# Rescheduled chunk loop of the DLRM tower: lookup, pick, selection and ScalarE copy steps moved within each 24-step body

A Trainium2 kernel in raw Bass, reviewed for correctness before it was run.

## The reference

~~~python
import numpy as np
import jax
import jax.numpy as jnp
def _softmax(x, axis=-1):
    return jax.nn.softmax(x, axis=axis)
def _gelu(x):
    return jax.nn.gelu(x, approximate=True)
def _silu(x):
    return jax.nn.silu(x)
def _sigmoid(x):
    return jax.nn.sigmoid(x)
def _layernorm(x, axis=-1, eps=1e-05):
    m = jnp.mean(x, axis=axis, keepdims=True)
    v = jnp.var(x, axis=axis, keepdims=True)
    return (x - m) / jnp.sqrt(v + eps)
def _scatter_add(tgt, idx, src, axis=0):
    return tgt.at[idx].add(src)
def _segment_sum(src, seg, n):
    return jax.ops.segment_sum(src, seg, n)
kernel_name = 'mk_dlrm_tower_d1_rec_r8_83852e'
def setup_inputs(seed: int=0):
    np.random.seed(seed)
    _w = jnp.asarray
    def _rec_inputs():
        import jax
        import jax.numpy as jnp
        _tk = jax.random.key(seed)
        dense_ctx = jax.random.normal(jax.random.fold_in(_tk, 190), (2048, 16), jnp.float32)
        ids = jnp.stack([jax.random.randint(jax.random.fold_in(_tk, 200 + f), (2048,), 0, v, jnp.int32) for f, v in enumerate([125000, 1000, 1250, 1000, 125000, 125000, 1250, 12500, 12500, 12500, 1000, 1250, 1000, 12500, 12500, 1250, 1000, 12500, 1250, 1000, 1000, 1000, 1250, 1000, 1000, 12500, 1250, 1000, 1000, 1000, 1000, 1000, 1000, 1000, 1250, 12500, 1000, 1000, 1000])], axis=1)
        tbl_0 = 0.05 * jax.random.normal(jax.random.fold_in(_tk, 500 + 0), (125000, 64), jnp.float32)
        tbl_1 = 0.05 * jax.random.normal(jax.random.fold_in(_tk, 500 + 1), (1000, 64), jnp.float32)
        tbl_2 = 0.05 * jax.random.normal(jax.random.fold_in(_tk, 500 + 2), (1250, 64), jnp.float32)
        tbl_3 = 0.05 * jax.random.normal(jax.random.fold_in(_tk, 500 + 3), (1000, 64), jnp.float32)
        tbl_4 = 0.05 * jax.random.normal(jax.random.fold_in(_tk, 500 + 4), (125000, 64), jnp.float32)
        tbl_5 = 0.05 * jax.random.normal(jax.random.fold_in(_tk, 500 + 5), (125000, 64), jnp.float32)
        tbl_6 = 0.05 * jax.random.normal(jax.random.fold_in(_tk, 500 + 6), (1250, 64), jnp.float32)
        tbl_7 = 0.05 * jax.random.normal(jax.random.fold_in(_tk, 500 + 7), (12500, 64), jnp.float32)
        tbl_8 = 0.05 * jax.random.normal(jax.random.fold_in(_tk, 500 + 8), (12500, 64), jnp.float32)
        tbl_9 = 0.05 * jax.random.normal(jax.random.fold_in(_tk, 500 + 9), (12500, 64), jnp.float32)
        tbl_10 = 0.05 * jax.random.normal(jax.random.fold_in(_tk, 500 + 10), (1000, 64), jnp.float32)
        tbl_11 = 0.05 * jax.random.normal(jax.random.fold_in(_tk, 500 + 11), (1250, 64), jnp.float32)
        tbl_12 = 0.05 * jax.random.normal(jax.random.fold_in(_tk, 500 + 12), (1000, 64), jnp.float32)
        tbl_13 = 0.05 * jax.random.normal(jax.random.fold_in(_tk, 500 + 13), (12500, 64), jnp.float32)
        tbl_14 = 0.05 * jax.random.normal(jax.random.fold_in(_tk, 500 + 14), (12500, 64), jnp.float32)
        tbl_15 = 0.05 * jax.random.normal(jax.random.fold_in(_tk, 500 + 15), (1250, 64), jnp.float32)
        tbl_16 = 0.05 * jax.random.normal(jax.random.fold_in(_tk, 500 + 16), (1000, 64), jnp.float32)
        tbl_17 = 0.05 * jax.random.normal(jax.random.fold_in(_tk, 500 + 17), (12500, 64), jnp.float32)
        tbl_18 = 0.05 * jax.random.normal(jax.random.fold_in(_tk, 500 + 18), (1250, 64), jnp.float32)
        tbl_19 = 0.05 * jax.random.normal(jax.random.fold_in(_tk, 500 + 19), (1000, 64), jnp.float32)
        tbl_20 = 0.05 * jax.random.normal(jax.random.fold_in(_tk, 500 + 20), (1000, 64), jnp.float32)
        tbl_21 = 0.05 * jax.random.normal(jax.random.fold_in(_tk, 500 + 21), (1000, 64), jnp.float32)
        tbl_22 = 0.05 * jax.random.normal(jax.random.fold_in(_tk, 500 + 22), (1250, 64), jnp.float32)
        tbl_23 = 0.05 * jax.random.normal(jax.random.fold_in(_tk, 500 + 23), (1000, 64), jnp.float32)
        tbl_24 = 0.05 * jax.random.normal(jax.random.fold_in(_tk, 500 + 24), (1000, 64), jnp.float32)
        tbl_25 = 0.05 * jax.random.normal(jax.random.fold_in(_tk, 500 + 25), (12500, 64), jnp.float32)
        tbl_26 = 0.05 * jax.random.normal(jax.random.fold_in(_tk, 500 + 26), (1250, 64), jnp.float32)
        tbl_27 = 0.05 * jax.random.normal(jax.random.fold_in(_tk, 500 + 27), (1000, 64), jnp.float32)
        tbl_28 = 0.05 * jax.random.normal(jax.random.fold_in(_tk, 500 + 28), (1000, 64), jnp.float32)
        tbl_29 = 0.05 * jax.random.normal(jax.random.fold_in(_tk, 500 + 29), (1000, 64), jnp.float32)
        tbl_30 = 0.05 * jax.random.normal(jax.random.fold_in(_tk, 500 + 30), (1000, 64), jnp.float32)
        tbl_31 = 0.05 * jax.random.normal(jax.random.fold_in(_tk, 500 + 31), (1000, 64), jnp.float32)
        tbl_32 = 0.05 * jax.random.normal(jax.random.fold_in(_tk, 500 + 32), (1000, 64), jnp.float32)
        tbl_33 = 0.05 * jax.random.normal(jax.random.fold_in(_tk, 500 + 33), (1000, 64), jnp.float32)
        tbl_34 = 0.05 * jax.random.normal(jax.random.fold_in(_tk, 500 + 34), (1250, 64), jnp.float32)
        tbl_35 = 0.05 * jax.random.normal(jax.random.fold_in(_tk, 500 + 35), (12500, 64), jnp.float32)
        tbl_36 = 0.05 * jax.random.normal(jax.random.fold_in(_tk, 500 + 36), (1000, 64), jnp.float32)
        tbl_37 = 0.05 * jax.random.normal(jax.random.fold_in(_tk, 500 + 37), (1000, 64), jnp.float32)
        tbl_38 = 0.05 * jax.random.normal(jax.random.fold_in(_tk, 500 + 38), (1000, 64), jnp.float32)
        _rk = jax.random.fold_in(_tk, 7)
        W_top1 = 0.0363456 * jax.random.normal(jax.random.fold_in(_tk, 801), (757, 512), jnp.float32)
        W_top2 = 0.0441942 * jax.random.normal(jax.random.fold_in(_tk, 802), (512, 256), jnp.float32)
        W_top3 = 0.0625 * jax.random.normal(jax.random.fold_in(_tk, 803), (256, 1), jnp.float32)
        b_top1 = jnp.zeros((512,), jnp.float32)
        b_top2 = jnp.zeros((256,), jnp.float32)
        return (dense_ctx, ids, tbl_0, tbl_1, tbl_2, tbl_3, tbl_4, tbl_5, tbl_6, tbl_7, tbl_8, tbl_9, tbl_10, tbl_11, tbl_12, tbl_13, tbl_14, tbl_15, tbl_16, tbl_17, tbl_18, tbl_19, tbl_20, tbl_21, tbl_22, tbl_23, tbl_24, tbl_25, tbl_26, tbl_27, tbl_28, tbl_29, tbl_30, tbl_31, tbl_32, tbl_33, tbl_34, tbl_35, tbl_36, tbl_37, tbl_38, W_top1, b_top1, W_top2, b_top2, W_top3)
    dense_ctx, ids, tbl_0, tbl_1, tbl_2, tbl_3, tbl_4, tbl_5, tbl_6, tbl_7, tbl_8, tbl_9, tbl_10, tbl_11, tbl_12, tbl_13, tbl_14, tbl_15, tbl_16, tbl_17, tbl_18, tbl_19, tbl_20, tbl_21, tbl_22, tbl_23, tbl_24, tbl_25, tbl_26, tbl_27, tbl_28, tbl_29, tbl_30, tbl_31, tbl_32, tbl_33, tbl_34, tbl_35, tbl_36, tbl_37, tbl_38, W_top1, b_top1, W_top2, b_top2, W_top3 = _rec_inputs()
    def _L0_rec_setup():
        import jax, jax.numpy as jnp
        import numpy as np
        NUM_FIELDS = 39
        _ROW, _COL = np.triu_indices(NUM_FIELDS, k=1)
        key = jax.random.key(seed)
        x = jax.random.normal(key, (2048, NUM_FIELDS, 64), dtype=jnp.float32)
        return {'x': x}
    _L0_rec_all = _L0_rec_setup()
    _L0_rec_in = {k: v for k, v in _L0_rec_all.items() if k in ()}
    del _L0_rec_all
    return {'dense_ctx': dense_ctx, 'ids': ids, 'tbl_0': tbl_0, 'tbl_1': tbl_1, 'tbl_2': tbl_2, 'tbl_3': tbl_3, 'tbl_4': tbl_4, 'tbl_5': tbl_5, 'tbl_6': tbl_6, 'tbl_7': tbl_7, 'tbl_8': tbl_8, 'tbl_9': tbl_9, 'tbl_10': tbl_10, 'tbl_11': tbl_11, 'tbl_12': tbl_12, 'tbl_13': tbl_13, 'tbl_14': tbl_14, 'tbl_15': tbl_15, 'tbl_16': tbl_16, 'tbl_17': tbl_17, 'tbl_18': tbl_18, 'tbl_19': tbl_19, 'tbl_20': tbl_20, 'tbl_21': tbl_21, 'tbl_22': tbl_22, 'tbl_23': tbl_23, 'tbl_24': tbl_24, 'tbl_25': tbl_25, 'tbl_26': tbl_26, 'tbl_27': tbl_27, 'tbl_28': tbl_28, 'tbl_29': tbl_29, 'tbl_30': tbl_30, 'tbl_31': tbl_31, 'tbl_32': tbl_32, 'tbl_33': tbl_33, 'tbl_34': tbl_34, 'tbl_35': tbl_35, 'tbl_36': tbl_36, 'tbl_37': tbl_37, 'tbl_38': tbl_38, 'W_top1': W_top1, 'b_top1': b_top1, 'W_top2': W_top2, 'b_top2': b_top2, 'W_top3': W_top3}
def reference(dense_ctx, ids, tbl_0, tbl_1, tbl_2, tbl_3, tbl_4, tbl_5, tbl_6, tbl_7, tbl_8, tbl_9, tbl_10, tbl_11, tbl_12, tbl_13, tbl_14, tbl_15, tbl_16, tbl_17, tbl_18, tbl_19, tbl_20, tbl_21, tbl_22, tbl_23, tbl_24, tbl_25, tbl_26, tbl_27, tbl_28, tbl_29, tbl_30, tbl_31, tbl_32, tbl_33, tbl_34, tbl_35, tbl_36, tbl_37, tbl_38, W_top1, b_top1, W_top2, b_top2, W_top3):
    import jax
    import jax.numpy as jnp
    def _L0_rec_ref(x):
        import jax, jax.numpy as jnp
        import numpy as np
        NUM_FIELDS = 39
        _ROW, _COL = np.triu_indices(NUM_FIELDS, k=1)
        s = jnp.sum(x, axis=-1)
        return s[:, _ROW] * s[:, _COL]
    e = jnp.stack([tbl_0[ids[:, 0]], tbl_1[ids[:, 1]], tbl_2[ids[:, 2]], tbl_3[ids[:, 3]], tbl_4[ids[:, 4]], tbl_5[ids[:, 5]], tbl_6[ids[:, 6]], tbl_7[ids[:, 7]], tbl_8[ids[:, 8]], tbl_9[ids[:, 9]], tbl_10[ids[:, 10]], tbl_11[ids[:, 11]], tbl_12[ids[:, 12]], tbl_13[ids[:, 13]], tbl_14[ids[:, 14]], tbl_15[ids[:, 15]], tbl_16[ids[:, 16]], tbl_17[ids[:, 17]], tbl_18[ids[:, 18]], tbl_19[ids[:, 19]], tbl_20[ids[:, 20]], tbl_21[ids[:, 21]], tbl_22[ids[:, 22]], tbl_23[ids[:, 23]], tbl_24[ids[:, 24]], tbl_25[ids[:, 25]], tbl_26[ids[:, 26]], tbl_27[ids[:, 27]], tbl_28[ids[:, 28]], tbl_29[ids[:, 29]], tbl_30[ids[:, 30]], tbl_31[ids[:, 31]], tbl_32[ids[:, 32]], tbl_33[ids[:, 33]], tbl_34[ids[:, 34]], tbl_35[ids[:, 35]], tbl_36[ids[:, 36]], tbl_37[ids[:, 37]], tbl_38[ids[:, 38]]], axis=1)
    z = _L0_rec_ref(e)
    z = z.reshape(z.shape[0], -1)
    h = jnp.concatenate([z, dense_ctx], axis=1)
    h = jnp.maximum(h @ W_top1 + b_top1, 0.0)
    h = jnp.maximum(h @ W_top2 + b_top2, 0.0)
    y = h @ W_top3
    return y
_drawn_inputs = setup_inputs
def setup_inputs(seed=0):
    import zlib
    import numpy as np
    out = dict(_drawn_inputs(seed))
    spreads = {'b_top1': (0.0, 0.1), 'b_top2': (0.0, 0.1)}
    factors = {}
    for name, (base, spread) in spreads.items():
        noise = np.random.default_rng([zlib.crc32(name.encode()), seed]).standard_normal(out[name].shape)
        drawn = base * np.exp(spread * noise) if base else spread * noise
        out[name] = jnp.asarray(drawn.astype(out[name].dtype))
    for name, factor in factors.items():
        out[name] = (out[name] * factor).astype(out[name].dtype)
    return out
~~~

## The kernel before

This version passed the check below.

~~~python
from contextlib import ExitStack
import concourse.bass as bass
from concourse import mybir
ALU = mybir.AluOpType
ACT = mybir.ActivationFunctionType
AX = mybir.AxisListType
F32 = mybir.dt.float32
BF16 = mybir.dt.bfloat16
F32R = mybir.dt.float32r
I32 = mybir.dt.int32
FIRST = 0
P = 128
BATCH = 2048
CHUNK = 512
CHUNKS = BATCH // CHUNK
TILES = CHUNK // P
DIM = 64
FIELDS = 39
DENSE = 16
VOCAB = [125000, 1000, 1250, 1000, 125000, 125000, 1250, 12500, 12500, 12500, 1000, 1250, 1000, 12500, 12500,
         1250, 1000, 12500, 1250, 1000, 1000, 1000, 1250, 1000, 1000, 12500, 1250, 1000, 1000, 1000, 1000,
         1000, 1000, 1000, 1250, 12500, 1000, 1000, 1000]
SHELVES = 125
SPLIT = 112
W8, W10, WMID = 8, 10, 100
F8 = [f for f in range(FIELDS) if VOCAB[f] == SHELVES * W8]
F10 = [f for f in range(FIELDS) if VOCAB[f] == SHELVES * W10]
EARLY = F8 + F10
LARGE = [f for f in range(FIELDS) if VOCAB[f] > SHELVES * WMID]
MIDDLE = [f for f in range(FIELDS) if VOCAB[f] == SHELVES * WMID]
NMID = 3
LATE = LARGE + MIDDLE
ORDER = EARLY + LATE
NE, NL = len(EARLY), len(LATE)
NFETCH = NL - NMID
NHOT = NE + NMID
LANE = 32
PER_GROUP = P // LANE
GROUPS = NE // PER_GROUP
GROUP_W = [W8 if ORDER[g * PER_GROUP] in F8 else W10 for g in range(GROUPS)]
G8 = GROUP_W.count(W8)
BATCHES = [(0, 3), (3, G8), (G8, GROUPS)]
PARTS = 3
RE, RL = PARTS * NE, PARTS * NL
PIECE = 25
PIECES = WMID // PIECE
STAGES = 4
PAIRS = FIELDS * (FIELDS - 1) // 2
EARLY_PAIRS = NE * (NE - 1) // 2
KCH = 6
KROWS = [P, P, EARLY_PAIRS - 2 * P, P, P, PAIRS - EARLY_PAIRS + DENSE - 2 * P]
H1, H2 = 512, 256
M1, M2 = H1 // P, H2 // P
ROUND = 12582912.0
QR_ROWS = CHUNKS * NHOT
C_PART, C_J8, C_J10, C_INV, C_OFF, C_NEGW = range(6)
O_SUM = 0
O_E1 = O_SUM + GROUPS * RE
O_E2 = O_E1 + KCH * P
O_L1 = O_E2 + 3 * P
O_L2 = O_L1 + P
O_ID = O_L2 + 3 * P
O_SLOT = O_ID + P
NCONST = O_SLOT + WMID
MID_STEPS = [1, 3, 5, 7]
GROUP_STEPS = [8, 9, 10, 12, 13, 14, 16]
SUM_STEPS = GROUP_STEPS[1:] + [17]
ROW_STEPS = [0, 2, 4]
PIECE_STEP = 17
ZRING = 3
def build_tower(nc, ids_rows, ids_cols, dense_t, tab8, tab10, late_tables, w1, w2, columns, fconst, bconst, out):
    assert EARLY_PAIRS <= 3 * P and sum(KROWS) == w1.shape[0] and QR_ROWS <= P
    with ExitStack() as ctx:
        def sb(name, shape, dt):
            return ctx.enter_context(nc.sbuf_tensor(name, shape, dt))
        def ps(name):
            return ctx.enter_context(nc.psum_tensor(name, [P, CHUNK], F32))
        def sem(name):
            return ctx.enter_context(nc.semaphore(name))
        shelf_dram = nc.dram_tensor("shelf_scratch", (CHUNKS, NHOT, CHUNK), BF16, kind="Internal").ap()
        slot_dram = nc.dram_tensor("slot_scratch", (CHUNKS, NHOT, CHUNK), BF16, kind="Internal").ap()
        fc = sb("fc", [P, 6], F32)
        bc = sb("bc", [P, NCONST], BF16)
        shelf_h = sb("shelf_h", [QR_ROWS, CHUNK], BF16)
        slot_h = sb("slot_h", [QR_ROWS, CHUNK], BF16)
        idc = sb("idc", [P, CHUNKS * TILES * NL], I32)
        idx = sb("idx", [P, TILES, NL], I32)
        mid_shelf = sb("mid_shelf", [P, CHUNKS * TILES, NMID], F32)
        mid_slot = sb("mid_slot", [P, CHUNKS * TILES * NMID], F32)
        stage = sb("stage", [P, STAGES, PER_GROUP * W10 * DIM], F32)
        tsum = sb("tsum", [P, NE, W10], F32)
        trest = sb("trest", [P, NE, W10], F32)
        tparts = sb("tparts", [P, NE, LANE], BF16)
        msum = sb("msum", [P, NMID, WMID], F32)
        mrest = sb("mrest", [P, NMID, WMID], F32)
        mparts = sb("mparts", [P, NMID, PARTS, WMID], BF16)
        shelf_b = sb("shelf_b", [P, NHOT, CHUNK], BF16)
        slot_b = sb("slot_b", [P, GROUPS, CHUNK], BF16)
        onehot = sb("onehot", [P, NHOT, CHUNK], BF16)
        picked = sb("picked", [P, GROUPS, CHUNK], BF16)
        mid_picked = sb("mid_picked", [P, NMID, WMID], F32)
        rows = sb("rows", [P, TILES, NL, DIM], F32)
        rsum = sb("rsum", [P, TILES, NL], F32)
        rrest = sb("rrest", [P, 2, TILES, NL], F32)
        rparts = sb("rparts", [P, TILES, PARTS, NL], BF16)
        s_early = sb("s_early", [RE, CHUNK], BF16)
        s_late = sb("s_late", [RL, CHUNK], BF16)
        factor = sb("factor", [P, CHUNK], F32)
        z = sb("z", [P, CHUNK], F32)
        idr = factor[0:QR_ROWS, :].bitcast(I32)
        shelf_f = z[0:QR_ROWS, :]
        z_hi = sb("z_hi", [P, ZRING, CHUNK], F32R)
        z_lo = sb("z_lo", [P, ZRING, CHUNK], F32R)
        dense = sb("dense", [DENSE, CHUNK], F32)
        w1_hi = sb("w1_hi", [P, KCH, H1], F32R)
        w1_lo = sb("w1_lo", [P, KCH, H1], F32R)
        w2_sb = sb("w2_sb", [P, M1, H2], F32)
        cols = sb("cols", [P, 2 * M2 + M1], F32)
        w3_sb, b1_sb, b2_sb = cols[:, 0:M2], cols[:, M2:M2 + M1], cols[:, M2 + M1:]
        hidden = sb("hidden", [P, M1 + M2, CHUNK], F32)
        w1_raw = hidden
        h1, h2 = hidden[:, 0:M1, :], hidden[:, M1:, :]
        y_sb = sb("y_sb", [1, CHUNK], F32)
        look = ps("look")
        early = ps("early")
        pa = ps("pa")
        pb = ps("pb")
        ph = [ps(f"ph{m}") for m in range(M1)]
        FIRST_BANKS = [look, ph[3]]
        SPREAD_BANKS = ph[0:3]
        sum_w = bc[:, O_SUM:O_E1].rearrange("p (g s) -> p g s", g=GROUPS)
        ident = bc[:, O_ID:O_ID + P]
        slots = bc[:, O_SLOT:NCONST]
        ids_in = sem("ids_in")
        consts_in = sem("consts_in")
        bconst_in = sem("bconst_in")
        idc_in = sem("idc_in")
        dense_in = sem("dense_in")
        w1_in = sem("w1_in")
        w2_in = sem("w2_in")
        w1_rounded = sem("w1_rounded")
        w1_split = sem("w1_split")
        stage_in = [sem(f"stage_in{i}") for i in range(STAGES)]
        stage_summed = sem("stage_summed")
        shelf_calc = sem("shelf_calc")
        shelf_spread = sem("shelf_spread")
        shelf_copied = sem("shelf_copied")
        shelf_ready = sem("shelf_ready")
        slot_ready = sem("slot_ready")
        mid_calc = sem("mid_calc")
        scratch_shelf = sem("scratch_shelf")
        scratch_slot = sem("scratch_slot")
        shelf_in = [sem(f"shelf_in{g}") for g in range(GROUPS + 1)]
        slot_in = [sem(f"slot_in{n}") for n in range(PER_GROUP)]
        zeroed = sem("zeroed")
        table_split = sem("table_split")
        tparts_ready = sem("tparts_ready")
        mid_split = sem("mid_split")
        mparts_ready = sem("mparts_ready")
        onehot_ready = sem("onehot_ready")
        mid_onehot_ready = sem("mid_onehot_ready")
        looked_up = sem("looked_up")
        picked_ready = sem("picked_ready")
        mid_looked_up = sem("mid_looked_up")
        mid_ready = sem("mid_ready")
        idx_ready = sem("idx_ready")
        rows_in = [sem(f"rows_in{t}") for t in range(TILES)]
        rows_summed = [sem(f"rows_summed{t}") for t in range(TILES)]
        row_split = sem("row_split")
        rparts_ready = sem("rparts_ready")
        early_acc = sem("early_acc")
        early_ready = sem("early_ready")
        late_acc = sem("late_acc")
        late_ready = sem("late_ready")
        selected = sem("selected")
        factor_ready = sem("factor_ready")
        z_product = sem("z_product")
        dense_placed = sem("dense_placed")
        z_hi_ready = sem("z_hi_ready")
        z_lo_ready = sem("z_lo_ready")
        h1_acc = sem("h1_acc")
        h1_ready = sem("h1_ready")
        h2_acc = sem("h2_acc")
        h2_ready = sem("h2_ready")
        y_acc = sem("y_acc")
        y_ready = sem("y_ready")
        y_out = sem("y_out")
        block = ctx.enter_context(nc.Block())
        @block.sync
        def _(sp):
            sp.dma_start(idr[:, :], ids_rows).then_inc(ids_in, 16)
            sp.dma_start(fc[:, :], fconst).then_inc(consts_in, 16)
            def to_stage(use, n, src):
                if use >= STAGES:
                    sp.wait_ge(stage_summed, use - STAGES + 1)
                for a, b in ((0, SPLIT), (SPLIT, SHELVES)):
                    sp.dma_start(stage[a:b, use % STAGES, 0:n], src[a:b, :]).then_inc(stage_in[use % STAGES], 16)
            def load_group(g):
                n = PER_GROUP * GROUP_W[g] * DIM
                to_stage(g, n, tab8[:, g * n:(g + 1) * n] if g < G8 else tab10[:, (g - G8) * n:(g - G8 + 1) * n])
            def load_shelves(c, first, last):
                for g in range(first, last):
                    a, b = g * PER_GROUP, min((g + 1) * PER_GROUP, NHOT)
                    sp.dma_start(shelf_b[:, a:b, :],
                                 shelf_dram[bass.ds(c, 1), a:b, :].rearrange("c f n -> c (f n)").partition_broadcast(P)
                                 ).then_inc(shelf_in[g], 16)
            def load_slots(c):
                for lane in range(PER_GROUP):
                    sp.dma_start(slot_b[lane * LANE:(lane + 1) * LANE, :, :],
                                 slot_dram[bass.ds(c, 1), 0:NE, :].rearrange("c (g l) n -> l c g n", l=PER_GROUP)[lane]
                                 .partition_broadcast(LANE)).then_inc(slot_in[lane], 16)
            load_group(0)
            load_group(1)
            sp.wait_ge(slot_ready, 1)
            sp.dma_start(slot_dram.rearrange("c f n -> (c f) n"), slot_h[:, :]).then_inc(scratch_slot, 16)
            load_group(2)
            load_group(3)
            sp.dma_start(shelf_dram.rearrange("c f n -> (c f) n"), shelf_h[:, :]).then_inc(scratch_shelf, 16)
            sp.wait_ge(scratch_slot, 16)
            load_slots(0)
            for g in range(STAGES, GROUPS):
                load_group(g)
            a = 0
            for k in range(KCH):
                for r0, r1 in ((0, SPLIT), (SPLIT, KROWS[k])):
                    sp.dma_start(w1_raw[r0:r1, k, :], w1[a + r0:a + r1, :]).then_inc(w1_in, 16)
                a += KROWS[k]
            sp.dma_start(w2_sb[:, :, :], w2.rearrange("(k p) n -> p k n", p=P)).then_inc(w2_in, 16)
            sp.wait_ge(scratch_shelf, 16)
            sp.wait_ge(onehot_ready, GROUPS)
            load_shelves(1, 0, GROUPS + 1)
            for i in range(NMID):
                for q in range(PIECES):
                    src = late_tables[NFETCH + i].rearrange("(q r) d -> q (r d)", q=SHELVES)
                    to_stage(GROUPS + i * PIECES + q, PIECE * DIM, src[:, q * PIECE * DIM:(q + 1) * PIECE * DIM])
                if i == 0:
                    sp.wait_ge(picked_ready, GROUPS)
                    load_slots(1)
            with sp.Fori(2, CHUNKS) as c:
                sp.wait_ge(onehot_ready, c * GROUPS)
                load_shelves(c, 0, GROUPS)
                sp.wait_ge(mid_onehot_ready, c - 1)
                load_shelves(c, GROUPS, GROUPS + 1)
                sp.wait_ge(picked_ready, c * GROUPS)
                load_slots(c)
        @block.gpsimd
        def _(pool):
            pool.dma_start(idc[:, :], ids_cols).then_inc(idc_in, 16)
            pool.wait_ge(idc_in, 16)
            def fetch(c, t, fields):
                pool.tensor_copy(idx[:, t, 0:fields], idc[:, bass.ds((c * TILES + t) * NL, fields)]
                                 ).then_inc(idx_ready, 1)
                pool.wait_ge(idx_ready, c * TILES + t + 1)
                pool.nop(nofuse=True)
                for k in range(fields):
                    pool.indirect_dma_start(rows[:, t, k, :], None, late_tables[k],
                                            bass.IndirectOffsetOnAxis(ap=idx[:, t, k:k + 1], axis=0)
                                            ).then_inc(rows_in[t], 16)
            for t in range(TILES):
                fetch(0, t, NL)
            with pool.Fori(1, CHUNKS) as c:
                for t in range(TILES):
                    pool.wait_ge(rows_summed[t], c)
                    fetch(c, t, NFETCH)
        def rows_landed(c, first):
            return 16 * NL if first else 16 * NL + 16 * NFETCH * c
        @block.vector
        def _(dve):
            dve.wait_ge(ids_in, 16)
            dve.wait_ge(consts_in, 16)
            dve.tensor_scalar(shelf_f[:, :], idr[:, :], fc[0:QR_ROWS, C_INV:C_INV + 1],
                              fc[0:QR_ROWS, C_OFF:C_OFF + 1], ALU.mult, ALU.add).then_inc(shelf_calc, 1)
            dve.wait_ge(shelf_calc, 1)
            dve.tensor_scalar(shelf_h[:, :], shelf_f[:, :], ROUND, ROUND, ALU.add,
                              ALU.subtract).then_inc(shelf_ready, 1)
            dve.wait_ge(shelf_ready, 1)
            dve.scalar_tensor_tensor(out=slot_h[:, :], in0=shelf_h[:, :], scalar=fc[0:QR_ROWS, C_NEGW:C_NEGW + 1],
                                     in1=idr[:, :], op0=ALU.mult, op1=ALU.add).then_inc(slot_ready, 1)
            dve.memset(tparts[:, :, :], 0.0).then_inc(zeroed, 1)
            dve.wait_ge(idc_in, 16)
            mid_ids = idc[:, :].rearrange("p (t k) -> p t k", k=NL)[:, :, NFETCH:NL]
            dve.tensor_scalar(mid_shelf[:, :, :], mid_ids, 1.0 / WMID, 0.5 / WMID - 0.5, ALU.mult,
                              ALU.add).then_inc(mid_calc, 1)
            dve.wait_ge(mid_calc, 1)
            dve.tensor_scalar(mid_shelf[:, :, :], mid_shelf[:, :, :], ROUND, ROUND, ALU.add,
                              ALU.subtract).then_inc(mid_calc, 1)
            dve.wait_ge(mid_calc, 2)
            dve.scalar_tensor_tensor(out=mid_slot[:, :].rearrange("p (t k) -> p t k", k=NMID),
                                     in0=mid_shelf[:, :, :], scalar=-float(WMID), in1=mid_ids, op0=ALU.mult,
                                     op1=ALU.add).then_inc(mid_calc, 1)
            def split(value, rest, part, calc, base, done):
                dve.tensor_copy(part(0), value).then_inc(calc, 1)
                dve.wait_ge(calc, base + 1)
                dve.tensor_tensor(rest(0), value, part(0), ALU.subtract).then_inc(calc, 1)
                dve.wait_ge(calc, base + 2)
                dve.tensor_copy(part(1), rest(0)).then_inc(calc, 1)
                dve.wait_ge(calc, base + 3)
                dve.tensor_tensor(rest(1), rest(0), part(1), ALU.subtract).then_inc(calc, 1)
                dve.wait_ge(calc, base + 4)
                dve.tensor_copy(part(2), rest(1)).then_inc(done, 1)
            def sum_stage(use, n, o):
                dve.wait_ge(stage_in[use % STAGES], 32 * (use // STAGES + 1))
                dve.tensor_reduce(o, stage[0:SHELVES, use % STAGES, 0:n * DIM].rearrange("p (r d) -> p r d", d=DIM),
                                  AX.X, ALU.add).then_inc(stage_summed, 1)
            def onehots(c, g):
                a, b = g * PER_GROUP, min((g + 1) * PER_GROUP, NHOT)
                if c is FIRST:
                    dve.wait_ge(shelf_copied, b)
                else:
                    dve.wait_ge(shelf_in[g], 16 * c)
                dve.tensor_scalar(onehot[0:SHELVES, a:b, :], shelf_b[0:SHELVES, a:b, :],
                                  fc[0:SHELVES, C_PART:C_PART + 1], None, ALU.is_equal
                                  ).then_inc(onehot_ready if g < GROUPS else mid_onehot_ready, 1)
            def pick(c, g, bank):
                if g == 0:
                    for lane in range(PER_GROUP):
                        dve.wait_ge(slot_in[lane], 16 * (c + 1))
                dve.wait_ge(looked_up, c * GROUPS + g + 1)
                j = C_J8 if GROUP_W[g] == W8 else C_J10
                dve.scalar_tensor_tensor(out=picked[:, g, :], in0=slot_b[:, g, :], scalar=fc[:, j:j + 1],
                                         in1=bank[:, :], op0=ALU.is_equal, op1=ALU.mult).then_inc(picked_ready, 1)
            def pick_middle(c, t):
                dve.wait_ge(mid_looked_up, (c - 1) * TILES + t + 1)
                if t == 0:
                    dve.wait_ge(mid_calc, 3)
                else:
                    dve.wait_ge(mid_ready, ((c - 1) * TILES + t) * NMID)
                for i in range(NMID):
                    dve.scalar_tensor_tensor(out=mid_picked[:, i, :], in0=slots,
                                             scalar=mid_slot[:, bass.ds((c * TILES + t) * NMID + i, 1)],
                                             in1=look[:, i * WMID:(i + 1) * WMID], op0=ALU.is_equal, op1=ALU.mult,
                                             accum_out=rsum[:, t, NFETCH + i:NFETCH + i + 1]
                                             ).then_inc(mid_ready, 1)
            def sum_rows(c, t, first):
                n = NL if first else NFETCH
                dve.wait_ge(rows_in[t], rows_landed(c, first))
                dve.tensor_reduce(rsum[:, t, 0:n], rows[:, t, 0:n, :], AX.X, ALU.add).then_inc(rows_summed[t], 1)
            def split_rows(c, first):
                for t in range(TILES):
                    dve.wait_ge(rows_summed[t], c + 1)
                if not first:
                    dve.wait_ge(mid_ready, c * TILES * NMID)
                split(rsum[:, :, :], lambda i: rrest[:, i, :, :], lambda i: rparts[:, :, i, :], row_split, 4 * c,
                      rparts_ready)
            def multiply(c, k):
                if not (k == 0 and c is FIRST):
                    dve.wait_ge(z_lo_ready, c * KCH + k)
                dve.wait_ge(factor_ready, c * KCH + k + 1)
                dve.tensor_tensor(z[0:KROWS[k], :], factor[0:KROWS[k], :], pb[0:KROWS[k], :],
                                  ALU.mult).then_inc(z_product, 1)
            def remainder(c, k):
                dve.wait_ge(z_hi_ready, c * KCH + k + 1)
                dve.tensor_tensor(z_lo[0:KROWS[k], k % ZRING, :], z[0:KROWS[k], :],
                                  z_hi[0:KROWS[k], k % ZRING, :].bitcast(F32), ALU.subtract).then_inc(z_lo_ready, 1)
            for n, (a, b) in enumerate(BATCHES):
                w = GROUP_W[a]
                for g in range(a, b):
                    sum_stage(g, PER_GROUP * w, tsum[0:SHELVES, g * PER_GROUP:(g + 1) * PER_GROUP, 0:w])
                dve.wait_ge(stage_summed, b)
                if n == 0:
                    dve.wait_ge(zeroed, 1)
                fa, fb = a * PER_GROUP, b * PER_GROUP
                split(tsum[0:SHELVES, fa:fb, 0:w], lambda i: (trest, tsum)[i][0:SHELVES, fa:fb, 0:w],
                      lambda i: tparts[0:SHELVES, fa:fb, i * w:(i + 1) * w], table_split, 4 * n, tparts_ready)
                for g in range(a, b):
                    onehots(FIRST, g)
                if n > 0:
                    for g in range(*BATCHES[n - 1]):
                        pick(0, g, FIRST_BANKS[g % 2])
            for g in range(*BATCHES[-1]):
                pick(0, g, FIRST_BANKS[g % 2])
            multiply(FIRST, 0)
            for k in range(KCH):
                dve.wait_ge(w1_rounded, k + 1)
                dve.tensor_tensor(w1_lo[0:KROWS[k], k, :], w1_raw[0:KROWS[k], k, :],
                                  w1_hi[0:KROWS[k], k, :].bitcast(F32), ALU.subtract).then_inc(w1_split, 1)
                if k == 1:
                    remainder(0, 0)
                    multiply(0, 1)
            def sum_middle(n):
                i, q = divmod(n, PIECES)
                sum_stage(GROUPS + n, PIECE, msum[0:SHELVES, i, q * PIECE:(q + 1) * PIECE])
                if q == PIECES - 1:
                    dve.wait_ge(stage_summed, GROUPS + n + 1)
                    split(msum[0:SHELVES, i, :], lambda n: (mrest, msum)[n][0:SHELVES, i, :],
                          lambda n: mparts[0:SHELVES, i, n, :], mid_split, 4 * i, mparts_ready)
            def step(c, first=False, last=False):
                for k in range(KCH):
                    for m in range(M1):
                        at = k * M1 + m
                        if not last:
                            if at == 4:
                                onehots(c + 1, 0)
                            if at in GROUP_STEPS:
                                g = GROUP_STEPS.index(at)
                                if g + 1 < GROUPS:
                                    onehots(c + 1, g + 1)
                                pick(c + 1, g, look)
                            if at == 11:
                                onehots(c + 1, GROUPS)
                        if m == 0 and not (last and k == KCH - 1):
                            remainder(c + (k + 1) // KCH, (k + 1) % KCH)
                        if at in ROW_STEPS:
                            sum_rows(c, ROW_STEPS.index(at), first)
                        if at in MID_STEPS and not first:
                            pick_middle(c, MID_STEPS.index(at))
                        if first and at >= PIECE_STEP:
                            sum_middle(at - PIECE_STEP)
                    if k == 1:
                        sum_rows(c, TILES - 1, first)
                        split_rows(c, first)
                    if not (last and k >= KCH - 2):
                        multiply(c + (k + 2) // KCH, (k + 2) % KCH)
                if first:
                    for n in range(KCH * M1 - PIECE_STEP, NMID * PIECES):
                        sum_middle(n)
            step(0, first=True)
            with dve.Fori(1, CHUNKS - 1) as c:
                step(c)
            step(CHUNKS - 1, last=True)
        @block.scalar
        def _(act):
            act.dma_start(bc[:, :], bconst).then_inc(bconst_in, 16)
            act.dma_start(dense[:, :], dense_t[:, 0:CHUNK]).then_inc(dense_in, 16)
            act.dma_start(cols[:, :], columns).then_inc(w2_in, 16)
            for f in range(NE):
                act.wait_ge(shelf_spread, f + 1)
                act.copy(shelf_b[:, f, :], SPREAD_BANKS[f % 3][:, :]).then_inc(shelf_copied, 1)
            act.wait_ge(w1_in, 16 * 2 * KCH)
            for k in range(KCH):
                act.copy(w1_hi[0:KROWS[k], k, :], w1_raw[0:KROWS[k], k, :]).then_inc(w1_rounded, 1)
            def round_z(c, k, last=False):
                act.wait_ge(selected, c * KCH + k + 1)
                act.copy(factor[0:KROWS[k], :], pa[0:KROWS[k], :]).then_inc(factor_ready, 1)
                act.wait_ge(z_product, c * KCH + k + 1)
                if k == KCH - 1:
                    act.wait_ge(dense_in, 16 * (c + 1))
                    act.copy(z[0:DENSE, :], dense[:, :]).then_inc(dense_placed, 1)
                    act.wait_ge(dense_placed, c + 1)
                    if not last:
                        act.dma_start(dense[:, :], dense_t[:, bass.ds((c + 1) * CHUNK, CHUNK)]).then_inc(dense_in, 16)
                act.copy(z_hi[0:KROWS[k], k % ZRING, :], z[0:KROWS[k], :]).then_inc(z_hi_ready, 1)
            act.wait_ge(early_acc, 1)
            act.copy(s_early[:, :], early[0:RE, :]).then_inc(early_ready, 1)
            act.wait_ge(w2_in, 32)
            round_z(0, 0)
            round_z(0, 1)
            def step(c, last=False):
                for k in range(KCH):
                    if k == 1:
                        act.wait_ge(late_acc, c + 1)
                        act.copy(s_late[:, :], look[0:RL, :]).then_inc(late_ready, 1)
                    if k == 4 and not last:
                        act.wait_ge(early_acc, c + 2)
                        act.copy(s_early[:, :], early[0:RE, :]).then_inc(early_ready, 1)
                    if not (last and k >= KCH - 2):
                        round_z(c + (k + 2) // KCH, (k + 2) % KCH, last)
                for m in range(M1):
                    act.wait_ge(h1_acc, c * M1 + m + 1)
                    act.activation(h1[:, m, :], ph[m][:, :], ACT.Relu, bias=b1_sb[:, m:m + 1]).then_inc(h1_ready, 1)
                for m in range(M2):
                    act.wait_ge(h2_acc, c * M2 + m + 1)
                    act.activation(h2[:, m, :], ph[m][:, :], ACT.Relu, bias=b2_sb[:, m:m + 1]).then_inc(h2_ready, 1)
                act.wait_ge(y_acc, c + 1)
                act.copy(y_sb[:, :], ph[2][0:1, :]).then_inc(y_ready, 1)
                act.wait_ge(y_ready, c + 1)
                act.dma_start(out[:, bass.ds(c * CHUNK, CHUNK)], y_sb[:, :]).then_inc(y_out, 16)
            step(0)
            with act.Fori(1, CHUNKS - 1) as c:
                act.wait_ge(y_out, 16 * c)
                step(c)
            act.wait_ge(y_out, 16 * (CHUNKS - 1))
            step(CHUNKS - 1, last=True)
            act.wait_ge(y_out, 16 * CHUNKS)
        @block.tensor
        def _(pe):
            pe.wait_ge(bconst_in, 16)
            def lookup(c, g, bank):
                pe.wait_ge(onehot_ready, c * GROUPS + g + 1)
                for lane in range(PER_GROUP):
                    f = g * PER_GROUP + lane
                    mm = pe.matmul(bank[lane * LANE:(lane + 1) * LANE, :], tparts[0:SHELVES, f, :],
                                   onehot[0:SHELVES, f, :], start=True, stop=True)
                mm.then_inc(looked_up, 1)
            def sum_lanes(c, g):
                pe.wait_ge(picked_ready, c * GROUPS + g + 1)
                mm = pe.matmul(early[0:RE, :], sum_w[:, g, :], picked[:, g, :], start=(g == 0),
                               stop=(g == GROUPS - 1))
                if g == GROUPS - 1:
                    mm.then_inc(early_acc, 1)
            def lookup_middle(c, t):
                if t == 0:
                    pe.wait_ge(mid_onehot_ready, c)
                    pe.wait_ge(mparts_ready, NMID)
                else:
                    pe.wait_ge(mid_ready, ((c - 1) * TILES + t) * NMID)
                for i in range(NMID):
                    for part in range(PARTS):
                        mm = pe.matmul(look[:, i * WMID:(i + 1) * WMID], onehot[0:SHELVES, NE + i, t * P:(t + 1) * P],
                                       mparts[0:SHELVES, i, part, :], start=(part == 0), stop=(part == PARTS - 1))
                mm.then_inc(mid_looked_up, 1)
            def transpose_late(c, first):
                pe.wait_ge(rparts_ready, c + 1)
                if not first:
                    pe.wait_ge(mid_ready, c * TILES * NMID)
                for t in range(TILES):
                    mm = pe.matmul(look[0:RL, t * P:(t + 1) * P], rparts[:, t, :, :].rearrange("p a f -> p (a f)"),
                                   ident, start=True, stop=True)
                mm.then_inc(late_acc, 1)
            def select(c, k):
                n = KROWS[k]
                def pick_rows(bank, o_early=None, o_late=None):
                    if o_early is not None:
                        mm = pe.matmul(bank[0:n, :], bc[0:RE, o_early:o_early + n], s_early[:, :],
                                       start=True, stop=o_late is None)
                    if o_late is not None:
                        mm = pe.matmul(bank[0:n, :], bc[0:RL, o_late:o_late + n], s_late[:, :],
                                       start=o_early is None, stop=True)
                    return mm
                if k == 0:
                    pe.wait_ge(early_ready, c + 1)
                if k == 3:
                    pe.wait_ge(late_ready, c + 1)
                if not (k == 0 and c is FIRST):
                    pe.wait_ge(z_product, c * KCH + k)
                pick_rows(pa, O_E1 + k * P, O_L1 if k == 5 else None)
                if k < 3:
                    pick_rows(pb, O_E2 + k * P).then_inc(selected, 1)
                else:
                    pick_rows(pb, None, O_L2 + (k - 3) * P).then_inc(selected, 1)
            pe.wait_ge(shelf_ready, 1)
            for f in range(NE):
                if f >= 3:
                    pe.wait_ge(shelf_copied, f - 2)
                pe.matmul(SPREAD_BANKS[f % 3][:, :], ident[0:QR_ROWS, f:f + 1].to_broadcast([QR_ROWS, P]),
                          shelf_h[:, :], start=True, stop=True).then_inc(shelf_spread, 1)
            for a, b in BATCHES:
                for g in range(a, b):
                    pe.wait_ge(tparts_ready, BATCHES.index((a, b)) + 1)
                    if g >= 2:
                        pe.wait_ge(picked_ready, g - 1)
                    lookup(0, g, FIRST_BANKS[g % 2])
                    if g > 0:
                        sum_lanes(0, g - 1)
            sum_lanes(0, GROUPS - 1)
            select(FIRST, 0)
            select(0, 1)
            pe.wait_ge(w2_in, 32)
            pe.wait_ge(w1_split, KCH)
            def step(c, first=False, last=False):
                for k in range(KCH):
                    pe.wait_ge(z_lo_ready, c * KCH + k + 1)
                    n = KROWS[k]
                    for m in range(M1):
                        if k == 0 and m == 2 and not first:
                            pe.wait_ge(y_ready, c)
                        hi, lo = w1_hi[0:n, k, m * P:(m + 1) * P], w1_lo[0:n, k, m * P:(m + 1) * P]
                        pe.matmul(ph[m][:, :], hi, z_hi[0:n, k % ZRING, :], start=(k == 0), stop=False)
                        pe.matmul(ph[m][:, :], hi, z_lo[0:n, k % ZRING, :], start=False, stop=False)
                        mm = pe.matmul(ph[m][:, :], lo, z_hi[0:n, k % ZRING, :], start=False, stop=(k == KCH - 1))
                        if k == KCH - 1:
                            mm.then_inc(h1_acc, 1)
                        at = k * M1 + m
                        if not last and at in GROUP_STEPS:
                            g = GROUP_STEPS.index(at)
                            if g > 0:
                                pe.wait_ge(picked_ready, (c + 1) * GROUPS + g)
                            lookup(c + 1, g, look)
                        if not last and at in SUM_STEPS:
                            sum_lanes(c + 1, SUM_STEPS.index(at))
                        if not first and at in MID_STEPS:
                            lookup_middle(c, MID_STEPS.index(at))
                    if k == 1:
                        transpose_late(c, first)
                    if not (last and k >= KCH - 2):
                        select(c + (k + 2) // KCH, (k + 2) % KCH)
                for k in range(M1):
                    pe.wait_ge(h1_ready, c * M1 + max(k + 1, M2))
                    for m in range(M2):
                        mm = pe.matmul(ph[m][:, :], w2_sb[:, k, m * P:(m + 1) * P], h1[:, k, :],
                                       start=(k == 0), stop=(k == M1 - 1))
                        if k == M1 - 1:
                            mm.then_inc(h2_acc, 1)
                for m in range(M2):
                    pe.wait_ge(h2_ready, c * M2 + m + 1)
                    mm = pe.matmul(ph[2][0:1, :], w3_sb[:, m:m + 1], h2[:, m, :], start=(m == 0),
                                   stop=(m == M2 - 1))
                mm.then_inc(y_acc, 1)
            step(0, first=True)
            with pe.Fori(1, CHUNKS - 1) as c:
                step(c)
            step(CHUNKS - 1, last=True)
def _pairs():
    early = [(a, b) for a in range(NE) for b in range(a + 1, NE)]
    late = [(a, b) for a in range(NE) for b in range(NE, FIELDS)]
    late += [(a, b) for a in range(NE, FIELDS) for b in range(a + 1, FIELDS)]
    late[2 * P:2 * P] = [None] * DENSE
    return [early[0:P], early[P:2 * P], early[2 * P:], late[0:P], late[P:2 * P], late[2 * P:]]
def _w1_rows(np):
    index = {pair: n for n, pair in enumerate(zip(*(x.tolist() for x in np.triu_indices(FIELDS, k=1))))}
    rows, dense = [], PAIRS
    for chunk in _pairs():
        for pair in chunk:
            if pair is None:
                rows.append(dense)
                dense += 1
            else:
                rows.append(index[tuple(sorted((ORDER[pair[0]], ORDER[pair[1]])))])
    return np.array(rows)
def _shape_constants(np):
    fconst = np.zeros((P, 6), np.float32)
    p = np.arange(P)
    fconst[:, C_PART] = p
    for col, w in ((C_J8, W8), (C_J10, W10)):
        r = p % LANE
        fconst[:, col] = np.where(r < PARTS * w, r % w, -1)
    for row in range(QR_ROWS):
        f = row % NHOT
        w = VOCAB[ORDER[f]] // SHELVES if f < NE else WMID
        fconst[row, C_INV] = 1.0 / w
        fconst[row, C_OFF] = 0.5 / w - 0.5
        fconst[row, C_NEGW] = -w
    bconst = np.zeros((P, NCONST), np.float32)
    for g in range(GROUPS):
        w = GROUP_W[g]
        for lane in range(PER_GROUP):
            for i in range(PARTS):
                a = lane * LANE + i * w
                bconst[a:a + w, O_SUM + g * RE + i * NE + g * PER_GROUP + lane] = 1
    for k, chunk in enumerate(_pairs()):
        for r, pair in enumerate(chunk):
            for place, o_early, o_late in zip(pair or (), (O_E1 + k * P, O_E2 + k * P), (O_L1, O_L2 + (k - 3) * P)):
                for i in range(PARTS):
                    if place < NE:
                        bconst[i * NE + place, o_early + r] = 1
                    else:
                        bconst[i * NL + place - NE, o_late + r] = 1
    bconst[p, O_ID + p] = 1
    bconst[:, O_SLOT:] = np.arange(WMID)
    return fconst, bconst
def kernel(**inputs):
    import numpy as np
    import concourse.bacc as bacc
    from concourse.bass_utils import run_bass_kernel_spmd
    nc = bacc.Bacc("TRN2", target_bir_lowering=False, num_devices=1)
    arrays = {}
    def dram(name, a):
        a = np.ascontiguousarray(a)
        arrays[name] = a
        return nc.dram_tensor(name, a.shape, mybir.dt.from_np(a.dtype), kind="ExternalInput").ap()
    ids = np.asarray(inputs["ids"])
    hot = np.array(EARLY + LATE[NFETCH:])
    by_field = ids.T[hot].reshape(NHOT, CHUNKS, CHUNK).transpose(1, 0, 2).reshape(QR_ROWS, CHUNK)
    by_row = ids[:, np.array(LATE)].reshape(BATCH // P, P, NL).transpose(1, 0, 2).reshape(P, -1)
    def shelves(fields):
        return np.concatenate([np.asarray(inputs[f"tbl_{f}"]).reshape(SHELVES, -1) for f in fields], axis=1)
    columns = np.concatenate([np.asarray(inputs[n]).reshape(-1, P).T for n in ("W_top3", "b_top1", "b_top2")], axis=1)
    fconst, bconst = _shape_constants(np)
    out = nc.dram_tensor("out", (1, BATCH), F32, kind="ExternalOutput").ap()
    build_tower(
        nc, dram("ids_rows", by_field), dram("ids_cols", by_row), dram("dense_t", np.asarray(inputs["dense_ctx"]).T),
        dram("tab8", shelves(F8)), dram("tab10", shelves(F10)), [dram(f"tab_{f}", inputs[f"tbl_{f}"]) for f in LATE],
        dram("w1", np.asarray(inputs["W_top1"])[_w1_rows(np)]), dram("w2", inputs["W_top2"]),
        dram("columns", columns), dram("fconst", fconst), dram("bconst", bconst.astype(np.dtype("bfloat16"))), out)
    r = run_bass_kernel_spmd(nc, [arrays], core_ids=[0])
    return r.results[0]["out"].reshape(BATCH, 1)
~~~

## The change

The change repacks the work interleaved with the first-layer matmuls, so that each engine waits less for the others. Middle-table lookups now take steps 0 to 3, row sums steps 4 to 6, and the next chunk's group lookups steps 8 to 14. The selection and multiply of pair chunk 3 move from the end of `k == 1` into step 8, which gives the transpose of the late sums time to be copied out. On ScalarE the `s_early` copy moves into `round_z(c, 5)`, `round_z(c + 1, 1)` follows the first-layer activations, and the `y_out` wait moves next to the write of `y_sb`.

~~~diff
--- before.py
+++ after.py
@@ -61,12 +61,12 @@
 O_L2 = O_L1 + P
 O_ID = O_L2 + 3 * P
 O_SLOT = O_ID + P
 NCONST = O_SLOT + WMID
-MID_STEPS = [1, 3, 5, 7]
-GROUP_STEPS = [8, 9, 10, 12, 13, 14, 16]
-SUM_STEPS = GROUP_STEPS[1:] + [17]
-ROW_STEPS = [0, 2, 4]
+MID_STEPS = [0, 1, 2, 3]
+GROUP_STEPS = [8, 9, 10, 11, 12, 13, 14]
+SUM_STEPS = GROUP_STEPS[1:] + [15]
+ROW_STEPS = [4, 5, 6]
 PIECE_STEP = 17
 ZRING = 3
 def build_tower(nc, ids_rows, ids_cols, dense_t, tab8, tab10, late_tables, w1, w2, columns, fconst, bconst, out):
     assert EARLY_PAIRS <= 3 * P and sum(KROWS) == w1.shape[0] and QR_ROWS <= P
@@ -395,11 +395,13 @@
                                 g = GROUP_STEPS.index(at)
                                 if g + 1 < GROUPS:
                                     onehots(c + 1, g + 1)
                                 pick(c + 1, g, look)
-                            if at == 11:
+                            if at == 7:
                                 onehots(c + 1, GROUPS)
-                        if m == 0 and not (last and k == KCH - 1):
+                        if at == 8:
+                            multiply(c, 3)
+                        if m == (k == 2) and not (last and k == KCH - 1):
                             remainder(c + (k + 1) // KCH, (k + 1) % KCH)
                         if at in ROW_STEPS:
                             sum_rows(c, ROW_STEPS.index(at), first)
                         if at in MID_STEPS and not first:
@@ -408,9 +410,9 @@
                             sum_middle(at - PIECE_STEP)
                     if k == 1:
                         sum_rows(c, TILES - 1, first)
                         split_rows(c, first)
-                    if not (last and k >= KCH - 2):
+                    if k != 1 and not (last and k >= KCH - 2):
                         multiply(c + (k + 2) // KCH, (k + 2) % KCH)
                 if first:
                     for n in range(KCH * M1 - PIECE_STEP, NMID * PIECES):
                         sum_middle(n)
@@ -431,8 +433,11 @@
                 act.copy(w1_hi[0:KROWS[k], k, :], w1_raw[0:KROWS[k], k, :]).then_inc(w1_rounded, 1)
             def round_z(c, k, last=False):
                 act.wait_ge(selected, c * KCH + k + 1)
                 act.copy(factor[0:KROWS[k], :], pa[0:KROWS[k], :]).then_inc(factor_ready, 1)
+                if k == KCH - 1 and not last:
+                    act.wait_ge(early_acc, c + 2)
+                    act.copy(s_early[:, :], early[0:RE, :]).then_inc(early_ready, 1)
                 act.wait_ge(z_product, c * KCH + k + 1)
                 if k == KCH - 1:
                     act.wait_ge(dense_in, 16 * (c + 1))
                     act.copy(z[0:DENSE, :], dense[:, :]).then_inc(dense_placed, 1)
@@ -444,33 +449,34 @@
             act.copy(s_early[:, :], early[0:RE, :]).then_inc(early_ready, 1)
             act.wait_ge(w2_in, 32)
             round_z(0, 0)
             round_z(0, 1)
-            def step(c, last=False):
+            def step(c, first=False, last=False):
                 for k in range(KCH):
                     if k == 1:
                         act.wait_ge(late_acc, c + 1)
                         act.copy(s_late[:, :], look[0:RL, :]).then_inc(late_ready, 1)
+                    if k < 4:
+                        round_z(c, k + 2, last)
                     if k == 4 and not last:
-                        act.wait_ge(early_acc, c + 2)
-                        act.copy(s_early[:, :], early[0:RE, :]).then_inc(early_ready, 1)
-                    if not (last and k >= KCH - 2):
-                        round_z(c + (k + 2) // KCH, (k + 2) % KCH, last)
+                        round_z(c + 1, 0)
                 for m in range(M1):
                     act.wait_ge(h1_acc, c * M1 + m + 1)
                     act.activation(h1[:, m, :], ph[m][:, :], ACT.Relu, bias=b1_sb[:, m:m + 1]).then_inc(h1_ready, 1)
+                if not last:
+                    round_z(c + 1, 1)
                 for m in range(M2):
                     act.wait_ge(h2_acc, c * M2 + m + 1)
                     act.activation(h2[:, m, :], ph[m][:, :], ACT.Relu, bias=b2_sb[:, m:m + 1]).then_inc(h2_ready, 1)
                 act.wait_ge(y_acc, c + 1)
+                if not first:
+                    act.wait_ge(y_out, 16 * c)
                 act.copy(y_sb[:, :], ph[2][0:1, :]).then_inc(y_ready, 1)
                 act.wait_ge(y_ready, c + 1)
                 act.dma_start(out[:, bass.ds(c * CHUNK, CHUNK)], y_sb[:, :]).then_inc(y_out, 16)
-            step(0)
+            step(0, first=True)
             with act.Fori(1, CHUNKS - 1) as c:
-                act.wait_ge(y_out, 16 * c)
                 step(c)
-            act.wait_ge(y_out, 16 * (CHUNKS - 1))
             step(CHUNKS - 1, last=True)
             act.wait_ge(y_out, 16 * CHUNKS)
         @block.tensor
         def _(pe):
@@ -569,11 +575,13 @@
                         if not last and at in SUM_STEPS:
                             sum_lanes(c + 1, SUM_STEPS.index(at))
                         if not first and at in MID_STEPS:
                             lookup_middle(c, MID_STEPS.index(at))
+                        if at == 8:
+                            select(c, 3)
                     if k == 1:
                         transpose_late(c, first)
-                    if not (last and k >= KCH - 2):
+                    elif not (last and k >= KCH - 2):
                         select(c + (k + 2) // KCH, (k + 2) % KCH)
                 for k in range(M1):
                     pe.wait_ge(h1_ready, c * M1 + max(k + 1, M2))
                     for m in range(M2):
~~~

## The check

The check is the build for the chip, then a run in the instruction-level simulator with its race detector on. The run must end, and the outputs must be finite and agree with the reference within bounds. The ways it can end:

A. it passes
B. a data race: two accesses to the same memory (SBUF, PSUM or DRAM) that nothing orders, a PSUM bank conflict among them
C. a semaphore race: a wait that different increments can meet, or an increment or clear that is not ordered with a wait and can change what the wait sees
D. deadlock or hang: instructions wait on each other for ever, whether the build finds the cycle, the simulator stops, or the run times out
E. NaN or inf turns up in an output or on the way
F. wrong values: finite, but they differ from the reference by more than the check allows
G. a read of memory that was never written or still holds another tile's data, or an access out of bounds
H. the build refuses the kernel: no space, an operand or instruction that the hardware rules do not allow, or a check of the builder such as low-precision accumulation
I. the chip stops the program with an error

## The review, before the run

Sizes: `GROUPS` = 7, `NL` = 11, `RL` = 33, `KCH` = 6, and `at` runs from 0 to 23.

**PSUM bank `look` (least trusted).** It has three uses per step: `lookup_middle(c, t)`, `transpose_late(c)` and `lookup(c + 1, g, look)`.
- Picks to middle lookups: `sum_lanes(c, 6)` at step 15 of the previous trip waits for `picked_ready` c*7+7, so the last pick has read the bank before step 0. Safe.
- Middle lookups to transpose: `pe.wait_ge(mid_ready, c * TILES * NMID)`. Safe.
- Transpose to group lookup: ScalarE reads `look[0:RL, :]` into `s_late` and increments `late_ready`. Before the change, PE ran `select(c, 3)` right after `transpose_late`. Its `pe.wait_ge(late_ready, c + 1)` therefore stood ahead of `lookup(c + 1, 0, look)` at step 8.
- Now `k == 1` issues only the transpose. At step 8 PE issues `lookup(c + 1, 0, look)` first and `select(c, 3)` after it, so the `late_ready` wait comes too late to protect the bank.

The waits PE does pass before that lookup do not help:
- `z_lo_ready` >= c*6+3 comes from `remainder(c, 2)` at DVE step 4. That follows `round_z(c, 2)`, which ScalarE issues before it waits for `late_acc`.
- `onehot_ready` >= (c+1)*7+1 comes from `onehots(c + 1, 0)`, also at DVE step 4, before `split_rows(c)`.
- `picked_ready` is skipped because `g` is 0.
- DVE first learns of the `s_late` copy through `factor_ready` in `multiply(c, 3)`, which follows `pick(c + 1, 0, look)`.

Lanes 0 and 1 of the lookup write partitions 0–63, and ScalarE reads partitions 0–32 over the same 512 columns. The write and the read are unordered in steps 0, 1 and 2; the last step has no lookup. DVE's `pick(c + 1, 0, look)` is also unordered with ScalarE's read. The Trainium skill's PSUM page says two engines on one bank and quadrant at once is a collision, reads against reads included.

Only three N=512 matmuls separate transpose and lookup, roughly 650 ns when warm. The ScalarE copy takes about (172+512)/1.2 = 570 ns plus semaphore delay. Timing might hide the overlap, but no edge orders it.

**Checked and found safe**
- Select order stays 2, 3, 4, 5, 0, 1, and multiply order matches. `z_product` protects `pa`, `pb` and `factor`.
- `z`: `multiply(c, 3)` at step 8 follows `remainder(c, 2)` at step 4. `remainder(c, 3)` at step 9 precedes `multiply(c, 4)`.
- Ring of 3: `select(c, 3)` follows the k=0 matmuls that read slot 0.
- `s_early`: every select reads it. The new copy sits after `act.wait_ge(selected, c * KCH + k + 1)` with k=5, so `select(c, 5)` is done. `early_acc` c+2 comes from step 15, before `select(c, 5)`, so there is no cycle.
- `round_z(c + 1, 1)` after the h1 activations needs `select(c + 1, 1)`, which PE issues before layer two. No cycle.
- Step 8 exchange: DVE's pick needs PE's lookup, which is issued before the select. DVE then multiplies. No cycle.
- `onehots(c + 1, GROUPS)` at step 7 follows `pick_middle(c, 3)` at step 3, so the old middle one-hots have been read. `mid_onehot_ready` counts are unchanged.
- `rsum`: middle columns 8–10 and fetched columns 0–7 are disjoint after the first trip.
- `y_sb`: `y_out` 16*c is waited for just before the copy.
- `ph` reuse still waits on `h1_ready`, `h2_ready` and `y_ready`.
- Shapes, dtypes, constants and arithmetic are unchanged.

Chances: A 8%, B 85%, C 1%, D 3%, E 0.5%, F 1.5%, G 0.5%, H 0.3%, I 0.2%.

Forecast: B

## The result

The version failed with a data race.

~~~text
PsumBankConflict: PSUM bank conflict (core 0): Activation READ(look) and the earlier PE WRITE(look) both use PSUM bank 0, partitions 0-31, and nothing orders them: the earlier instruction is PE instruction #101 and engine Activation is only synchronized with PE instructions through #97. Two engines may not access one 2048-byte PSUM bank within the same 32-partition quadrant at the same time, reads included and whether or not their bytes overlap (here partitions 0-31 on PE and 0-32 on Activation): the bank is one single-ported RAM per partition and the hardware does not arbitrate. On trn2 the NEFF runs to completion and NRT reports TRAINIUM_NC_ERROR_TYPE_PSUM_COLLISION (NRT_EXEC_COMPLETED_WITH_ERR, code 1004), a colliding read can return corrupted data and a colliding Activation or DVE write is mostly dropped; measured for every pairing of a PE write, an Activation read or write and a DVE read or write in one block, clean across quadrants and across banks. Order the two with a semaphore wait, or put them on different banks. (neuron-cc's scheduler fences such pairs, in a pass concourse does not run; Tile serializes the accesses to each PSUM bank.)
Prior Instruction I-1523 :  PE Matmult wait:S[onehot_ready]>=8 out=[dt.float32@look_set:[[512, 32], [1, 512]]] in=[dt.bfloat16@onehot_set:[[15872, 125], [1, 512]], dt.bfloat16@tparts_set:[[896, 125], [1, 32]]] start_tensor_calc=True stop_tensor_calc=True tile_size=(128, 32) tile_position=(0, 0) 
Current Instruction I-1172 : ACT TensorCopy wait:S[late_acc]>=1 out=[dt.bfloat16@s_late_set:[[512, 33], [1, 512]]] in=[dt.float32@look_set:[[512, 33], [1, 512]]]  update:S[late_ready]++1
~~~

## The repair

A later version passed the same check. Against the failing version:

~~~diff
--- before.py
+++ after.py
@@ -571,6 +571,8 @@
                             g = GROUP_STEPS.index(at)
                             if g > 0:
                                 pe.wait_ge(picked_ready, (c + 1) * GROUPS + g)
+                            else:
+                                pe.wait_ge(late_ready, c + 1)
                             lookup(c + 1, g, look)
                         if not last and at in SUM_STEPS:
                             sum_lanes(c + 1, SUM_STEPS.index(at))
~~~

## Why

**The fault.** PSUM tensor `look` passes from one use to the next within a step. PE writes the transposed late sums into it (`transpose_late`). ScalarE copies them out with `act.copy(s_late[:, :], look[0:RL, :]).then_inc(late_ready, 1)`. PE then reuses the bank at step 8 with `lookup(c + 1, g, look)`. That reuse has to wait for the copy.

**What ordered it before.** In the passing version `k == 1` ended with `transpose_late(c, first)` and then `select(c, 3)`. That select contains `if k == 3: pe.wait_ge(late_ready, c + 1)`. The wait was written for reading `s_late`. As PE runs in order, it also held the group lookup at step 8 behind ScalarE's copy.

**What the change did.** The line `elif not (last and k >= KCH - 2):` drops the select from the end of `k == 1`. The new lines `if at == 8:` and `select(c, 3)` stand after the lookup code of the same step. PE therefore writes `look` first and waits for `late_ready` second. Group 0 has no other guard: `if g > 0:` skips `picked_ready`, whose count at g = 0 would cover only the picks of chunk c and not the copy. The `onehot_ready` and `z_lo_ready` waits come from DVE work that does not depend on the `s_late` copy.

**Matching the message.** `late_acc` >= 1 and `onehot_ready` >= 8 are the values for c = 0. PE matmuls up to the first transpose are:
- spread: 28
- first-chunk lookups and lane sums: 28 + 7
- selects 0 and 1: 4
- `k = 0`: 12, and `select(0, 2)`: 2
- `k = 1`: 12

These make 93, and the four transposes are 94 to 97. The three matmuls of `k = 2`, `m = 0` are 98 to 100, so lane 0 of `lookup(1, 0, look)` is 101. This agrees with "#101" and "only synchronized with PE instructions through #97": `late_acc` covers the last transpose and nothing after it. The reported instruction writes 32 rows at tile position (0, 0), and ScalarE reads partitions 0–32. Both use the same 512 columns.

In the order the simulator reports, the PE write came before the read. This is therefore more than a shared bank: in that order, lookup results with `start=True` replace late sums that have not yet been copied.

**The repair.** The new branch `else: pe.wait_ge(late_ready, c + 1)` holds the group 0 lookup until ScalarE's copy has completed. `late_ready` rises once per step, so c + 1 is the right count on every trip. It is a cure, because it restores the missing edge at the write itself.

It also orders DVE's `pick(c + 1, 0, look)`, which waits for `looked_up` from that lookup. It adds no cycle: the copy needs `late_acc`, which PE has already issued, and `round_z(c, 2)`, whose result PE has already waited for through `z_lo_ready`. The later wait inside `select(c, 3)` stays; in the steps that run a lookup it is already met.

**Unrelated lines.** The new `MID_STEPS` and `ROW_STEPS` have no part in it. `GROUP_STEPS` changed, but its first entry was 8 before and after. The moved `s_early` copy, the placement of `round_z(c + 1, 1)` and the `y_out` wait were left as they were, and the repaired version passed with them.

**Not settled.** The check stopped at c = 0. The same code runs for c = 1 and 2, so the race should recur there (not run). How wrong the outputs would have been is not shown.

## On a chip

Yes, it can. The Trainium skill's PSUM page says that a TensorE write and a ScalarE read on one bank and quadrant at once raise `PSUM_COLLISION` (status 1004) and that the read mostly returns wrong data. By the code, if the lookup lands before the copy has read the bank, `s_late` takes lookup results in place of late sums, without any need for a same-cycle collision; how often either happens on a chip is not shown.

## The review in hindsight

The review was right in both letter and place. The deciding step was to list the uses of `look` within one step and ask which PE wait proved that ScalarE's copy was done. It found that `late_ready` is waited for only inside `select(c, 3)`, now issued after `lookup(c + 1, 0, look)`. It then ruled out `z_lo_ready`, `onehot_ready` and `picked_ready` one by one, and traced the first two back to the DVE step that signals them. The tool's pair of instructions is the pair it named.

One small flaw lies in the timing aside, "roughly 650 ns when warm". It applies a bf16 rate to matmuls whose operands are declared `F32R`, without a source for that dtype. The forecast did not rest on it, since it ends with "no edge orders it". The simulator's order had the write first.

## What to carry to other kernels

When a block that contains a wait is moved later in an engine's program, list everything that used to run behind that wait, as well as the data the wait was named for. Here a wait written for an SBUF operand was also the only guard on one reuse of a PSUM bank. For each PSUM bank with several uses per trip, check that each new writer is ordered after every earlier reader of the bank, the first item of a group included, whose previous reader may not be the one that the group's usual wait covers.
